# A change to a kernel

A Trainium2 kernel in raw Bass. Each change is traced through the code before it is run; then its result is given, and at the end why.

## The inputs

From the reference program:

~~~python
kernel_name = 'mk_early_fusion_embed_d1_tok_img768_r4_867a82'
~~~

The reference program's inputs, by name, type and shape:

~~~text
x: float32 [32, 3, 96, 96]
x_txt: int32 [32, 128]
L0_tok_stem_w: float32 [96, 3, 4, 4]
L0_tok_stem_b: float32 [96]
L0_tok_bn1_g: float32 [96]
L0_tok_bn1_b: float32 [96]
L0_tok_bn1_m: float32 [96]
L0_tok_bn1_v: float32 [96]
L0_tok_off_w: float32 [32, 96, 4, 4]
L0_tok_off_b: float32 [32]
L0_tok_dcn_w: float32 [192, 96, 4, 4]
L0_tok_dcn_b: float32 [192]
L0_tok_bn2_g: float32 [192]
L0_tok_bn2_b: float32 [192]
L0_tok_bn2_m: float32 [192]
L0_tok_bn2_v: float32 [192]
L0_txt_weight: float32 [50257, 192]
L0_attn_Wq: float32 [192, 192]
L0_attn_bq: float32 [192]
L0_attn_Wk: float32 [192, 192]
L0_attn_bk: float32 [192]
L0_attn_Wv: float32 [192, 192]
L0_attn_bv: float32 [192]
L0_attn_Wo: float32 [192, 192]
L0_attn_bo: float32 [192]
L0_ffn_w1: float32 [512, 192, 16]
L0_ffn_w2: float32 [192, 512, 16]
~~~

## The kernel

This version passes the check below. Parts that the changes do not touch are left out, as marked.

~~~python
from contextlib import ExitStack
import concourse.bass as bass
from concourse import mybir
ALU = mybir.AluOpType
ACT = mybir.ActivationFunctionType
F32 = mybir.dt.float32
F32R = mybir.dt.float32r
BF16 = mybir.dt.bfloat16
I32 = mybir.dt.int32
AX_X = mybir.AxisListType.X
P = 128
B = 32
D = 192
# ... lines 14 to 16 left out
TAPS = K * K
HS = 24
PIX = HS * HS
HO = 6
VIS = HO * HO
TXT = 128
TOK = VIS + TXT
ROWS = TOK // 2
PAIRS = B // 2
# ... lines 26 to 31 left out
PIXC = ROWC * HS
NPIXC = -(-HS // ROWC)
PADPIX = NPIXC * PIXC
LASTPIX = PIX - (NPIXC - 1) * PIXC
# ... lines 36 to 46 left out
VT = B * VIS // P
OT = ALL // P
class Step:
    def __init__(self, engine, sem, base=0):
        self.engine, self.sem, self.base, self.n = engine, sem, base, 0
    def mark(self, ins):
        ins.then_inc(self.sem, 1)
        self.n += 1
        return self.n
    def after(self, n):
        self.engine.wait_ge(self.sem, self.base + n)
    def run(self, ins):
        self.after(self.mark(ins))
def memories(nc, stack):
    def sb(name, shape, dt=F32):
        return stack.enter_context(nc.sbuf_tensor(name, shape, dt))
    def ps(name, shape):
        return stack.enter_context(nc.psum_tensor(name, shape, F32))
    def sem(name):
        return stack.enter_context(nc.semaphore(name))
# ... lines 67 to 78 left out
        sb, ps, sem = memories(nc, stack)
        self.pix_neg = sb("pixel_neg", [P, NPIXC + 1])
        self.ident = front.ident
        self.rows = sb("deform_rows", [P, 2, D])
# ... lines 83 to 112 left out
class Text:
    GROUP = 4
    PACED = 12
    CHUNKS = B // GROUP
    STEPS = 3 + GROUP + 1 + GROUP + 1
    def __init__(self, nc, stack, txt_scr, table, room):
        sb, ps, sem = memories(nc, stack)
        self.txt_scr, self.table = txt_scr, table
# ... lines 121 to 126 left out
        self.idx_in, self.emb_in = sem("text_index_in"), [sem(f"text_in{c}") for c in range(self.CHUNKS)]
        self.step, self.ready = sem("text_step"), sem("text_ready")
        self.out = [sem(f"text_out{u}") for u in range(2)]
    def form(self, nc, dve, c):
# ... lines 131 to 147 left out
        nc.vector.tensor_tensor(q, e, q, ALU.add).then_inc(self.ready, 1)
    def gather(self, pool, b):
        pool.indirect_dma_start(self.emb[:, b, :], None, self.table,
                                bass.IndirectOffsetOnAxis(self.idx[:, b:b + 1], 0)).then_inc(self.emb_in[b // self.GROUP], 16)
    def store(self, engine, c):
        engine.wait_ge(self.ready, c + 1)
# ... lines 154 to 156 left out
def fold_norms(nc, dve, s, pow_done, vec, std, inv, half, shift):
# ... lines 158 to 160 left out
    dve.wait_ge(pow_done, 1)
# ... lines 162 to 169 left out
def stem_phase(nc, c, patches, stem_w, vec_in, ident_in, inv, shift, hT_all, by_pixel, room, pixel_out, pix_scr, text, txt_idx):
    UP = P // 2
    K1 = PATCH + 1
    with ExitStack() as stack:
        sb, ps, sem = memories(nc, stack)
# ... lines 175 to 180 left out
        ident = sb("stem_identity", [P, P])
        turned = ps("stem_turned", [P, 512])
# ... lines 183 to 193 left out
        block = stack.enter_context(nc.Block())
        @block.sync
        def _(sp):
# ... lines 197 to 200 left out
            sp.dma_start(ident[:], ident_in).then_inc(vectors_in, 16)
            def load(p, u):
                for i in range(2):
                    sp.dma_start(patch[u][UP * i:UP * i + PATCH, 0:PIX],
                                 patches[:, bass.ds(2 * p + i, 1), :].rearrange("p b n -> p (b n)")
                                 ).then_inc(patch_in[u], 16)
# ... lines 207 to 218 left out
            for p in range(PAIRS - RING):
                turn(p // RING, p % RING)
                for dst, src, done in c.loads[p:p + 1] if p < c.FIRST else ():
                    sp.dma_start(dst, src).then_inc(done, 16)
# ... lines 223 to 225 left out
        def _(pool):
            pool.memset(half[:, :], -0.5).then_inc(zeroed, 1)
            pool.memset(w_rows[:], 0.0).then_inc(zeroed, 1)
            pool.dma_start(text.idx[:, :], txt_idx).then_inc(text.idx_in, 16)
            pool.wait_ge(zeroed, 2)
            pool.wait_ge(bn, 1)
            pool.tensor_tensor(inv[0:C1, :], std[0:C1, :], half[0:C1, :], ALU.pow).then_inc(bn_pow, 1)
            pool.wait_ge(text.idx_in, 16)
            for p in range(text.PACED):
                pool.wait_ge(pix_done, 2 * p + 2)
                text.gather(pool, p)
        @block.vector
        def _(dve):
# ... lines 239 to 248 left out
            nc.vector.tensor_copy(w[:, 0:C1], turned[:, 0:C1]).then_inc(w_ready, 1)
            nc.vector.tensor_copy(w[:, C1:P], turned[:, 0:P - C1]).then_inc(w_ready, 1)
            def pair(t, u):
                p = RING * t + u
                for i in range(2):
                    dve.wait_ge(chan_read, 2 * p + i + 1)
                    y = hT_all[0:C1, bass.ds((2 * p + i) * PIX, PIX)]
                    nc.vector.scalar_tensor_tensor(y, y, SLOPE, y, ALU.mult, ALU.max).then_inc(chan_ready, 1)
                for i in range(2):
                    dve.wait_ge(pix_read, 2 * p + i + 1)
                    y = by_pixel[u][0:PIXC, i, :]
                    nc.vector.scalar_tensor_tensor(y, y, SLOPE, y, ALU.mult, ALU.max).then_inc(pix_ready, 1)
            with dve.Fori(0, PAIRS // RING) as t:
                for u in range(RING):
                    pair(t, u)
        @block.tensor
        def _(pe):
            pe.wait_ge(w_scaled, 4)
            nc.tensor.transpose(turned[:, 0:C1], w_rows[0:C1].rearrange("p i k -> p (i k)"),
                                ident[0:C1, 0:C1]).then_inc(w_turned, 1)
            pe.wait_ge(w_ready, 2)
            def pair(t, u, first=False):
                p = RING * t + u
                pe.wait_ge(patch_in[u], 32 * t + 32)
                x = [patch[u][UP * i:UP * (i + 1), :] for i in range(2)]
                of = [w[UP * i:UP * (i + 1), :] for i in range(2)]
                for h in range(2):
                    for i in range(2):
                        if h == 0 and not first:
                            pe.wait_ge(chan_read, 2 * p + i - 1)
                        last = nc.tensor.matmul(chan[:, i, h, 0:PIX // 2], of[i],
                                                x[i][:, h * PIX // 2:(h + 1) * PIX // 2], start=True, stop=True)
                        if h == 1:
                            last.then_inc(chan_done, 1)
                for part in range(NPIXC):
                    for i in range(2):
                        if part == 0 and not first:
                            pe.wait_ge(pix_read, 2 * p + i - 1)
                        last = nc.tensor.matmul(pix[0:PIXC, i, part * C1:(part + 1) * C1],
                                                x[i][:, part * PIXC:(part + 1) * PIXC],
                                                of[i][:, 0:C1], start=True, stop=True)
                        if part == NPIXC - 1:
                            last.then_inc(pix_done, 1)
            for u in range(RING):
                pair(0, u, u == 0)
            with pe.Fori(1, PAIRS // RING) as t:
                for u in range(RING):
                    pair(t, u)
        @block.scalar
        def _(act):
            def pair(t, u, first=False):
                p = RING * t + u
                for i in range(2):
                    act.wait_ge(chan_done, 2 * p + i + 1)
                    y = hT_all[0:C1, bass.ds((2 * p + i) * PIX, PIX)].rearrange("p (h n) -> p h n", h=2)
                    nc.scalar.activation(y, chan[0:C1, i, :, 0:PIX // 2], ACT.Copy).then_inc(chan_read, 1)
                for i in range(2):
                    act.wait_ge(pix_done, 2 * p + i + 1)
                    if i == 0 and not first:
                        act.wait_ge(pixel_out[u], 32 * t)
                    nc.scalar.activation(by_pixel[u][0:PIXC, i, :], pix[0:PIXC, i, 0:NPIXC * C1],
                                         ACT.Copy).then_inc(pix_read, 1)
            for u in range(RING):
                pair(0, u, True)
            with act.Fori(1, PAIRS // RING) as t:
                for u in range(RING):
                    pair(t, u)
def offset_phase(nc, c, inv, shift, hT_all, pixel_out, room, pos_scr, text, chunks):
# ... lines 317 to 319 left out
    with ExitStack() as stack:
        sb, ps, sem = memories(nc, stack)
# ... lines 322 to 325 left out
        pos = room[:, 0:GI * VIS]
# ... lines 327 to 333 left out
        block = stack.enter_context(nc.Block())
        @block.sync
        def _(sp):
            for n in chunks:
                text.store(sp, n)
            sp.wait_ge(pos_ready, 1)
            for g in range(NG):
                sp.dma_start(pos_scr[g * GI:(g + 1) * GI, :].rearrange("b (c n) -> c b n", n=VIS),
                             pos[g * C2:(g + 1) * C2, :].rearrange("c (b n) -> c b n", n=VIS)).then_inc(pos_out, 16)
            for u in range(RING):
                sp.wait_ge(pixel_out[u], 32 * (PAIRS // RING))
            sp.wait_ge(pos_out, 16 * NG)
        @block.scalar
        def _(act):
            for dst, src, done in c.loads[c.FIRST:]:
                act.dma_start(dst, src).then_inc(done, 16)
            act.wait_ge(c.attend_in, c.attend_count)
            for raw, high, low in zip(c.raw, c.high, c.low):
                nc.scalar.activation(high[:], raw[:, 0:2, :], ACT.Copy).then_inc(w_high, 1)
                nc.scalar.activation(low[:, 1, :], raw[:, 2, :], ACT.Copy).then_inc(w_high, 1)
        @block.gpsimd
        def _(pool):
            pool.memset(ones[:], 1.0).then_inc(ones_set, 1)
            pool.wait_ge(ones_set, 1)
            pool.memset(c.ones_row[D1:P, :], 1.0).then_inc(ones_set, 1)
            for b in range(text.PACED, 2 * text.PACED):
                text.gather(pool, b)
        @block.tensor
        def _(pe):
            pe.wait_ge(c.offset_in, 64)
            taps = hT_all[0:C1, :].rearrange("p (b i r j s) -> p r s b i j", b=B, i=HO, r=K, j=HO, s=K)
            for kk in range(TAPS):
                for g in range(NG):
                    last = nc.tensor.matmul(acc[g * C2:(g + 1) * C2, 0:GI * VIS], w[0:C1, kk, :],
                                            taps[:, kk // K, kk % K, g * GI:(g + 1) * GI],
                                            start=(kk == 0), stop=(kk == TAPS - 1))
            last.then_inc(conv_done, 1)
            pe.wait_ge(ones_set, 1)
            pe.wait_ge(diag_ready, 4)
            for j in range(4):
                last = nc.tensor.matmul(spread[:, j * C1:(j + 1) * C1], ones[0:C1, :], diag[0:C1, j, :],
                                        start=True, stop=True)
            last.then_inc(spread_ready, 1)
        @block.vector
        def _(dve):
            dve.wait_ge(c.offset_in, 64)
            for j in range(4):
                of = (inv, shift)[j // 2]
                nc.vector.tensor_scalar(diag[0:C1, j, :], c.ident[0:C1, 0:C1], of[0:C1, j % 2 + 1:j % 2 + 2], None,
                                        ALU.mult).then_inc(diag_ready, 1)
            for n in chunks:
                text.form(nc, dve, n)
# ... lines 386 to 398 left out
            nc.vector.scalar_tensor_tensor(pos[:, :], acc[:, 0:GI * VIS], bias[:, 0:1], base[:, :],
                                           ALU.add, ALU.add).then_inc(pos_ready, 1)
            dve.wait_ge(spread_ready, 1)
            nc.vector.tensor_copy(c.rows[:], spread[:, 0:2 * D].rearrange("p (j d) -> p j d", j=2)
                                  ).then_inc(rows_ready, 1)
            dve.wait_ge(rows_ready, 1)
def sample_phase(nc, c, front, spare, pos_scr, pix_scr, samp_all, text, chunks):
    S2 = SAMPLES // 2
    with ExitStack() as stack:
        sb, ps, sem = memories(nc, stack)
        neg = c.pix_neg
        pos = [front.room[:, u * 2 * SAMPLES:(u + 1) * 2 * SAMPLES] for u in range(2)]
        h = [y[:].rearrange("p a n -> p (a n)")[:, 0:NPIXC * C1] for y in (front.x, front.xn)]
# ... lines 412 to 423 left out
        block = stack.enter_context(nc.Block())
        @block.sync
        def _(sp):
            def load(b, u):
                sp.dma_start(pos[u][0:PIXC, :], pos_scr[bass.ds(b, 1), :].rearrange("a n -> (a n)")
                             .partition_broadcast(PIXC)).then_inc(pos_in[u], 16)
            for u in range(2):
                load(u, u)
            for n in chunks:
                text.store(sp, n)
            with sp.Fori(1, B // 2) as t:
                for u in range(2):
                    sp.wait_ge(dist, 2 * t + u - 1)
                    load(2 * t + u, u)
        @block.gpsimd
        def _(pool):
            def load(b, u):
                pool.dma_start(h[u][0:PIXC, :], pix_scr[bass.ds(b, 1), :, :].rearrange("b p n -> p (b n)")
                               ).then_inc(h_in[u], 16)
            for u in range(2):
                load(u, u)
            for b in range(2 * text.PACED, B):
                text.gather(pool, b)
            with pool.Fori(1, B // 2) as t:
                for u in range(2):
                    pool.wait_ge(product, 2 * t + u - 1)
                    load(2 * t + u, u)
        @block.vector
        def _(dve):
            def weigh(t, u, first):
                s = Step(dve, clipped, 2 * (2 * t + u))
                dve.wait_ge(dist, 2 * t + u + 1)
                s.mark(nc.vector.tensor_scalar(hx[u][0:PIXC, :], hx[u][0:PIXC, :], 1.0, 1.0, ALU.min, ALU.subtract))
                s.run(nc.vector.tensor_scalar(dy[u][0:PIXC], dy[u][0:PIXC], 1.0, 1.0, ALU.min, ALU.subtract))
                if not first:
                    dve.wait_ge(product, 2 * t + u - 1)
                nc.vector.tensor_tensor(wt[0:PIXC, u], dy[u][0:PIXC],
                                        hx[u][0:PIXC, :].rearrange("p (a n) -> p a n", a=1)
                                        .to_broadcast([PIXC, NPIXC, SAMPLES]), ALU.mult).then_inc(weights, 1)
            for n in chunks:
                text.form(nc, dve, n)
            for u in range(2):
                weigh(0, u, True)
            with dve.Fori(1, B // 2) as t:
                for u in range(2):
                    weigh(t, u, False)
        @block.scalar
        def _(act):
# ... lines 472 to 482 left out
            def store(t, u):
                act.wait_ge(product, 2 * t + u + 1)
                nc.scalar.activation(
                    samp_all[0:C1, :, bass.ds((2 * t + u) * VIS, VIS)],
                    acc[0:C1, u, :, 0:S2].rearrange("p h (k n) -> p h k n", n=VIS), ACT.Copy).then_inc(stored, 1)
            distances(0, 0, True)
            distances(0, 1, True)
            with act.Fori(1, B // 2) as t:
# ... lines 491 to 495 left out
        @block.tensor
        def _(pe):
            def image(t, u, first):
                pe.wait_ge(h_in[u], 16 * t + 16)
                pe.wait_ge(weights, 2 * t + u + 1)
                if not first:
                    pe.wait_ge(stored, 2 * t + u - 1)
                for half in range(2):
                    for part in range(NPIXC):
                        rows = PIXC if part < NPIXC - 1 else LASTPIX
                        last = nc.tensor.matmul(acc[0:C1, u, half, 0:S2], h[u][0:rows, part * C1:(part + 1) * C1],
                                                wt[0:rows, u, part, half * S2:(half + 1) * S2],
                                                start=(part == 0), stop=(part == NPIXC - 1))
                last.then_inc(product, 1)
            for u in range(2):
                image(0, u, True)
# ... lines 512 to 518 stand in the diff
        acc = ps("deform_acc", [P, 4, 512])
        product = sem("deform_product")
        step = sem("deform_step")
        tok_ready = sem("deform_ready")
        tok_out = sem("deform_out")
        block = stack.enter_context(nc.Block())
        @block.sync
        def _(sp):
# ... lines 527 to 537 stand in the diff
            for t in range(VT):
                if t >= 4:
                    pe.wait_ge(step, 3 * (t - 4) + 1)
                for kk in range(TAPS):
                    last = nc.tensor.matmul(acc[:, t % 4, 0:D], samp_all[0:C1, kk, t * P:(t + 1) * P],
                                            w[0:C1, kk, :], start=(kk == 0), stop=(kk == TAPS - 1))
                last.then_inc(product, 1)
        @block.vector
        def _(dve):
            rows = c.rows
            s = Step(dve, step)
            for t in range(VT):
                dve.wait_ge(product, t + 1)
                y = tok[:, t, :]
                s.run(nc.vector.tensor_tensor(y, acc[:, t % 4, 0:D], rows[:, 0, :], ALU.mult))
                s.run(nc.vector.tensor_tensor(y, y, rows[:, 1, :], ALU.add))
                s.run(nc.vector.scalar_tensor_tensor(y, y, SLOPE, y, ALU.mult, ALU.max))
# ... lines 555 to 560 stand in the diff
    s.after(4)
    dve.sem_inc(held, 1)
    for n in range(4):
        last = s.mark(nc.vector.bn_aggr(mv[0:ROWS, n, :], stats[0:ROWS, n, :]))
    s.after(last)
    s.mark(nc.vector.tensor_scalar(ve[0:ROWS, :], mv[0:ROWS, :, 1], EPS, None, ALU.add))
def layer_rest(nc, dve, s, pow_done, pow_count, x, xn, mv, ve, rstd, tmp):
    s.n = LN_VAR
    dve.wait_ge(pow_done, pow_count)
    s.run(nc.vector.tensor_tensor(tmp[0:ROWS, :], rstd[0:ROWS, :], rstd[0:ROWS, :], ALU.mult))
    s.run(nc.vector.tensor_tensor(tmp[0:ROWS, :], tmp[0:ROWS, :], ve[0:ROWS, :], ALU.mult))
    s.run(nc.vector.tensor_scalar(tmp[0:ROWS, :], tmp[0:ROWS, :], -0.5, 1.5, ALU.mult, ALU.add))
    s.run(nc.vector.tensor_tensor(rstd[0:ROWS, :], rstd[0:ROWS, :], tmp[0:ROWS, :], ALU.mult))
    for n in range(4):
        last = nc.vector.tensor_scalar(xn[0:ROWS, n, 0:D], x[0:ROWS, n, :], mv[0:ROWS, n, 0:1],
                                       rstd[0:ROWS, n:n + 1], ALU.subtract, ALU.mult)
        if n < 3:
            s.mark(last)
# ... lines 579 to 584 stand in the diff
    def __init__(self, nc, stack):
        sb, ps, sem = memories(nc, stack)
        self.room = sb("spline_front", [P, self.ROOM])
        self.n, self.t, self.a, self.b = (self.room[:, k * 4 * HID:(k + 1) * 4 * HID] for k in range(4))
        self.ident = sb("identity_all", [P, P])
        self.x = sb("spline1_x", [P, 4, D])
        self.xn = sb("spline1_xn", [P, 4, 2 * D0])
        self.stats, self.mv = sb("spline1_stats", [P, 4, 6]), sb("spline1_mv", [P, 4, 2])
        self.ve, self.rstd, self.tmp, self.minus_half = (sb(f"spline1_{k}", [P, 4]) for k in ("ve", "rstd", "tmp", "half"))
        self.bias1, self.bias2, self.fold = sb("spline1_offset", [P, self.S1]), sb("spline2_offset", [P, 4]), sb("spline_fold", [P, 3])
# ... lines 595 to 600 stand in the diff
            sem(f"spline_{k}") for k in ("s_ready", "n_ready", "fold_ready", "t_ready"))
        self.a2_ready, self.b_ready, self.b2_ready = (sem(f"spline_{k}") for k in ("a2_ready", "b_ready", "b2_ready"))
        self.outer_ready, self.inner_ready, self.v_ready = (sem(f"spline_{k}") for k in ("outer", "inner", "v_ready"))
# ... lines 604 to 607 left out
    def numbers(self, pool):
        pool.memset(self.minus_half[:, :], -0.5).then_inc(self.half_set, 1)
        for n, v in enumerate((-6.0, -4.0, -2.0)):
            pool.memset(self.fold[:, n:n + 1], v).then_inc(self.fold_set, 1)
    def load(self, engine, h_scr, t):
        engine.dma_start(self.x[0:ROWS], h_scr[bass.ds(t * PT, PT), :].rearrange("(n p) d -> p n d", p=ROWS)
                         ).then_inc(self.x_in, 16)
    def power(self, pool, t):
        pool.wait_ge(self.ln, LN_STEPS * t + LN_VAR)
        pool.tensor_tensor(self.rstd[0:ROWS, :], self.ve[0:ROWS, :], self.minus_half[0:ROWS, :], ALU.pow
                           ).then_inc(self.pow_done, 1)
    def double(self, pool, t):
# ... lines 620 to 625 stand in the diff
    def norm_out(self, nc, dve, t, first=False):
        if not first:
            dve.wait_ge(self.xT_ready, t)
        layer_rest(nc, dve, Step(dve, self.ln, LN_STEPS * t), self.pow_done, t + 1, self.x, self.xn, self.mv, self.ve,
                   self.rstd, self.tmp).then_inc(self.xn_ready, 1)
    def turn(self, nc, pe, xT, t, first=False):
        pe.wait_ge(self.xn_ready, t + 1)
# ... lines 633 to 635 left out
        for i in range(2):
            for n in range(4):
                last = nc.tensor.transpose(xT[:, i, n * ROWS:(n + 1) * ROWS],
                                           self.xn[0:ROWS, n, i * D0:(i + 1) * D0], self.ident[0:ROWS, 0:ROWS])
# ... lines 640 to 676 left out
def attend_phase(nc, c, front, a, vis_scr, txt_scr, h_scr, w_raw, w1_in, total_scr, rec_scr):
# ... lines 678 to 684 left out
    with ExitStack() as stack:
        sb, ps, sem = memories(nc, stack)
        (wqh, wkh, wvh), (wql, wkl, wvl) = c.high, c.low
        wo, wo_in = sb("attend_wo", [P, HG, D]), sem("attend_wo_in")
        ident, piecer, maskr = c.ident, c.piecer, c.maskr
        pickr, minus_low, xe = c.pickr, c.minus_low, c.xe
        minus_half = sb("attend_half", [P, 4])
        x = [sb(f"attend_x{u}", [P, 4, D]) for u in range(2)]
        resid = [sb(f"attend_resid{u}", [P, 4, D]) for u in range(2)]
        xn = sb("attend_xn", [P, 4, D])
        stats, mv = sb("attend_stats", [P, 4, 6]), sb("attend_mv", [P, 4, 2])
        ve, rstd, tmp = (sb(f"attend_{k}", [P, 4]) for k in ("ve", "rstd", "tmp"))
        xh, xl, xr = (sb(f"attend_x_{k}", [P, PT], F32R) for k in ("high", "low", "rest"))
# ... lines 698 to 705 left out
        total = [c.rows[:, i, 0:PART] for i in range(2)]
# ... lines 707 to 713 left out
        dve_held, pe_held = sem("attend_dve_held"), sem("attend_pe_held")
        half_set = sem("attend_half_set")
        zeros_set = sem("attend_zeros")
        x_high = sem("attend_x_high")
        x_in = [sem(f"attend_x_in{u}") for u in range(2)]
        resid_in = [sem(f"attend_resid_in{u}") for u in range(2)]
        ln, pow_done, xn_ready = sem("attend_ln"), sem("attend_pow"), sem("attend_xn_ready")
        filled = [sem(f"spare_filled{i}") for i in range(2)]
# ... lines 722 to 730 left out
        block = stack.enter_context(nc.Block())
# ... lines 732 to 737 left out
        def use(t, k):
            n = len(START["X"] + START["Q"] + START["K"] + START["V"]) // 2 - k % 2 + NX // 2 * t + k // 2
            if isinstance(t, int):
                n += t == 0 and k < Y[k % 2]
                past = [j for j in range(NX) if j not in Y] if t == PAIRS else SKIPPED if t == PAIRS - 1 else []
                n -= sum(j < k and j % 2 == k % 2 for j in past)
                n -= sum(j % 2 == k % 2 for j in SKIPPED) if t == PAIRS else 0
# ... lines 745 to 767 stand in the diff
                sp.wait_ge(mix_ready, 2 * t + i + 1)
                sp.dma_start(total_scr[i], mixed[i][DH:P:32, :]).then_inc(total_out[i], 16)
# ... lines 770 to 777 left out
            def inverses_in(t, i):
                sp.wait_ge(rec_out[i], 16 * t + 16)
                for j in range(4):
                    sp.dma_start(spread[i][32 * j:32 * j + 32, :],
# ... lines 782 to 788 stand in the diff
                    sums_out(t, i)
                    sums_in(t, i)
# ... lines 791 to 802 left out
                leave(sp, PAIRS - 2 + u, u)
            for u in range(2):
# ... lines 805 to 811 stand in the diff
                pool.memset(va[u][:, :, :, 0:DH], 0.0).then_inc(zeros_set, 1)
                pool.memset(va[u][:, :, :, DH:32], 1.0).then_inc(zeros_set, 1)
# ... lines 814 to 823 stand in the diff
                front.power(pool, t)
                front.double(pool, t)
        @block.vector
# ... lines 827 to 840 stand in the diff
                dve.wait_ge(by_query, 4 * a + q + 1)
                nc.vector.tensor_reduce(mx[0:ROWS, n, 2 * h:2 * h + 2, 0:HG],
# ... lines 843 to 847 left out
            def low(at, count, dst, high, factor):
                bank, c = at
                cols = dst.shape[-1]
                dve.wait_ge(split, count)
                nc.vector.scalar_tensor_tensor(dst, high.bitcast(F32), factor, xb[:, bank, 0:cols], ALU.mult,
                                               ALU.add).then_inc(emptied[bank], 1)
            def low_x(t, i, at):
                bank, c = at
                dve.wait_ge(x_high, 3 * t + (1, 3)[i])
                dst, high = ((xl, xh), (xr, xr))[i]
                rows, to = ((slice(0, D0), slice(0, D0)), (slice(0, D1), slice(D1, P)))[i]
                nc.vector.tensor_tensor(dst[to, :], xb[rows, bank, 0:PT], high[rows, :].bitcast(F32),
# ... lines 860 to 873 left out
            def residual(tt, u, i, at):
                bank, c = at
                dve.wait_ge(filled[bank], c + 1)
                dve.wait_ge(resid_in[u], 48 * tt + 48)
                if i == 0 and not (isinstance(tt, int) and tt == 0):
# ... lines 879 to 884 left out
            def pair(tt, u, first=False, more=True, more2=True):
                t = 2 * tt + u
                last = isinstance(t, int) and t == PAIRS - 1
                spline = isinstance(t, int) and t == PAIRS - 2
                v = 1 - u
                splits = SPLIT0 + SPLITS * t
                for i in range(2):
# ... lines 892 to 895 left out
                    if i == 1 and more2:
                        norm_in(tt + 1, u)
                    if i == 1 and spline:
                        front.norm_in(nc, dve, 0)
# ... lines 900 to 917 left out
                    if i == 1 and more2:
                        norm_out(tt + 1, u, use(t, X[1]))
                    if i == 1 and spline:
                        front.norm_out(nc, dve, 0, True)
                    if i == 0 and more:
                        low_q(v, 2, use(t, Q[2]), splits + 3)
                    if i == 0 or more:
                        low_max(use(t, MAX[i]), splits + (8 if i == 1 else 4 if more else 1))
# ... lines 926 to 933 stand in the diff
                low_q(0, g, start(START["Q"][g]), g + 1)
            for g in range(HG):
# ... lines 936 to 940 left out
            norm_in(0, 1)
            norm_out(0, 1, start(START["X"][1]))
            pair(0, 0, first=True)
            pair(0, 1)
            with dve.Fori(1, PAIRS // 2 - 1) as tt:
                for u in range(2):
                    pair(tt, u)
            pair(PAIRS // 2 - 1, 0, more2=False)
            pair(PAIRS // 2 - 1, 1, more=False, more2=False)
            n, t, a, b = (y[:, 0:front.S1 * PT] for y in (front.n, front.t, front.a, front.b))
            front.norm_in(nc, dve, 1)
            weigh(PAIRS - 1, 0)
            front.norm_out(nc, dve, 1)
# ... lines 954 to 961 left out
        @block.scalar
        def _(act):
            def turned(i, at):
                bank, c = at
                rows = (D0, D1)[i]
                act.wait_ge(filled[bank], c + 1)
                for dst in ((xh,), (xr, xe))[i]:
                    nc.scalar.activation(dst[0:rows, :], xb[0:rows, bank, 0:PT], ACT.Copy).then_inc(x_high, 1)
            def high(dst, at):
                bank, c = at
                act.wait_ge(filled[bank], c + 1)
                nc.scalar.activation(dst, xb[:, bank, 0:dst.shape[-1]], ACT.Copy).then_inc(split, 1)
            def values(u, i, at):
                bank, c = at
                act.wait_ge(filled[bank], c + 1)
# ... lines 977 to 979 left out
            def mix_out(a, i, at, first):
                bank, c = at
                act.wait_ge(filled[bank], c + 1)
# ... lines 983 to 991 left out
            def pair(tt, u, first=False, more=True, more2=True):
                t = 2 * tt + u
                v = 1 - u
                last = isinstance(t, int) and t == PAIRS - 1
                for i in range(2):
                    expo(2 * t + i, 0)
                    if i == 0:
                        load(act, resid[u], resid_in[u], t)
                        if last:
                            act.wait_ge(front.xn_ready, 1)
                            act.wait_ge(h_out[1], 16)
                            front.load(act, h_scr, 1)
                        if more:
# ... lines 1005 to 1011 stand in the diff
                        act.wait_ge(front.fold_set, 3)
                        act.wait_ge(front.xT_ready, 1)
                        front.positions(nc, act, sc, front.t, 0)
                    elif isinstance(t, int) and t == PAIRS - 3:
                        act.wait_ge(h_out[0], 16)
                        front.load(act, h_scr, 0)
# ... lines 1018 to 1034 left out
            for i in range(2):
                turned(i, start(START["X"][i]))
# ... lines 1037 to 1044 left out
            pair(0, 0, first=True)
            pair(0, 1)
            with act.Fori(1, PAIRS // 2 - 2) as tt:
                for u in range(2):
                    pair(tt, u)
            for u in range(2):
                pair(PAIRS // 2 - 2, u, more2=u == 0)
            pair(PAIRS // 2 - 1, 0, more2=False)
            pair(PAIRS // 2 - 1, 1, more=False, more2=False)
# ... lines 1054 to 1059 left out
        @block.tensor
        def _(pe):
            pe.wait_ge(zeros_set, 5)
            def claim(at):
                bank, c = at
                if not (isinstance(c, int) and c == 0):
                    pe.wait_ge(emptied[bank], c)
                return bank
            def read(*at):
                for bank, c in at:
# ... lines 1070 to 1082 stand in the diff
                y, c = xb[:, bank, 0:PT], slice(g * P, (g + 1) * P)
                nc.tensor.matmul(y, high[:, 0, c], xh[:], start=True, stop=False)
                nc.tensor.matmul(y, high[:, 0, c], xl[:], start=False, stop=False)
                nc.tensor.matmul(y, low[:, 0, c], xh[:], start=False, stop=False)
                nc.tensor.matmul(y, high[:, 1, c], xr[:], start=False, stop=False)
                nc.tensor.matmul(y, low[0:D1 + 2, 1, c], xe[0:D1 + 2, :], start=False,
                                 stop=True).then_inc(filled[bank], 1)
            def values(i, at):
# ... lines 1091 to 1099 left out
                last.then_inc(filled[bank], 1)
            def queries_scores(a, u, i, q, first=False):
# ... lines 1102 to 1104 left out
                for g in range(HG):
                    for k in (k1[u], k2[u]):
                        for j in range(2):
                            r = slice(64 * h + 32 * j, 64 * h + 32 * j + 32)
                            nc.tensor.matmul(sc[0:ROWS, j, g * TOK:(g + 1) * TOK],
                                             q1[u][r, g, i * TOK + n * ROWS:i * TOK + (n + 1) * ROWS],
                                             k[r, g, i * TOK:(i + 1) * TOK],
                                             start=(g == 0 and k is k1[u]), stop=False)
# ... lines 1113 to 1123 left out
            def keys_scores(a, u, i, c, most, first=False):
                if not (first and c == 0):
                    pe.wait_ge(exped, 2 * a + c)
                for g in range(HG):
                    for k in (k1[u], k2[u]):
                        for j in range(4):
                            r = slice(32 * j, 32 * j + 32)
                            nc.tensor.matmul(tp[0:ROWS, j, g * TOK:(g + 1) * TOK],
                                             k[r, g, i * TOK + c * ROWS:i * TOK + (c + 1) * ROWS],
                                             q1[u][r, g, i * TOK:(i + 1) * TOK],
                                             start=(g == 0 and k is k1[u]), stop=False)
# ... lines 1135 to 1143 left out
            def turn_max(a, at):
                bank = claim(at)
                pe.wait_ge(doubled, a + 1)
                for n in range(2):
                    last = nc.tensor.transpose(xb[:, bank, n * ROWS:(n + 1) * ROWS],
                                               mx[0:ROWS, n, :, :].rearrange("p j g -> p (j g)"),
                                               ident[0:ROWS, 0:ROWS])
                last.then_inc(filled[bank], 1)
            def mix(a, u, i, c, at):
# ... lines 1153 to 1160 left out
                if c == 1:
                    last.then_inc(filled[bank], 1)
            def project_out(a, i, at):
# ... lines 1164 to 1170 left out
                last.then_inc(filled[bank], 1)
# ... lines 1172 to 1179 left out
            def pair(tt, u, first=False, more=True):
# ... lines 1181 to 1250 left out
def spline_phase(nc, front, a, h_scr, hid_scr, out, w_raw, w1_in):
# ... lines 1252 to 1263 left out
    with ExitStack() as stack:
        sb, ps, sem = memories(nc, stack)
# ... lines 1266 to 1281 left out
        bias2, x, xn = front.bias2, front.x, front.xn
# ... lines 1283 to 1294 left out
        xn_ready, twice, xT_ready = front.xn_ready, front.twice, front.xT_ready
# ... lines 1296 to 1304 left out
        block = stack.enter_context(nc.Block())
        @block.sync
        def _(sp):
            def reload(t):
                sp.wait_ge(xn_ready, t)
                front.load(sp, h_scr, t)
            def leave(t):
                for m in range(MC):
                    sp.wait_ge(emptied, MC * t + m + 1)
                    sp.dma_start(hid_scr[:, m, bass.ds(t * PT, PT)], hid[m][:]).then_inc(hid_out[m], 16)
            def load_x(q, u):
                sp.dma_start(x2[u], hid_scr[:, :, bass.ds(q * P, P)]).then_inc(x2_in[u], 16)
            def load_h(q, u):
                sp.dma_start(h[u], h_scr[bass.ds(q * P, P), :]).then_inc(h_in[u], 16)
# ... lines 1319 to 1329 left out
            sp.wait_ge(xn_ready, PAIRS)
# ... lines 1331 to 1339 left out
            def move_h(q, u, more=True):
                sp.wait_ge(y_ready, q + 1)
                sp.dma_start(out[bass.ds(q * P, P), :], y[u]).then_inc(y_out[u], 16)
# ... lines 1343 to 1364 left out
        def _(pool):
            with pool.Fori(2, PAIRS) as t:
                front.power(pool, t)
                front.double(pool, t)
        @block.vector
        def _(dve):
# ... lines 1371 to 1388 left out
            def take2(q, u, i):
# ... lines 1390 to 1392 left out
                for dst, n, v in ((f_high[i], n_[u][:, 0:SPLIT], v_high[u][:].bitcast(F32)),
                                  (f_low[i], n_[u][:, 0:SPLIT], v_low[u][:].bitcast(F32)),
                                  (f_rest[i], n_[u][:, SPLIT:C2_], b_[u][:, SPLIT:C2_])):
                    nc.vector.scalar_tensor_tensor(dst[:], n, MAGIC + i, v, ALU.is_equal, ALU.mult).then_inc(f_ready, 1)
# ... lines 1397 to 1469 left out
        def _(act):
# ... lines 1471 to 1563 left out
        def _(pe):
# ... lines 1565 to 1611 left out
            with pe.Fori(1, PAIRS - 2) as k:
# ... lines 1613 to 1617 left out
            with pe.Fori(1, OT // 2) as tt:
# ... lines 1619 to 1621 left out
def program(nc, a, out):
    def scratch(name, *shape):
        return nc.dram_tensor(name, shape, F32, kind="Internal").ap()
    txt_scr = scratch("txt_scr", B * TXT, D)
    pos_scr = scratch("pos_scr", B, 2 * SAMPLES)
    pix_scr = scratch("pix_scr", B, PIXC, NPIXC * C1)
    vis_scr = scratch("vis_scr", B * VIS, D)
    h_scr = scratch("h_scr", ALL, D)
    hid_scr = scratch("hid_scr", P, HID // P, ALL)
    with ExitStack() as stack:
        sb, ps, sem = memories(nc, stack)
        w1_in = sem("spline1_w_in")
        front = SplineFront(nc, stack)
        with ExitStack() as early:
# ... lines 1636 to 1638 left out
            w_dcn = flat[:, 0:TAPS * D].rearrange("p (k d) -> p k d", d=D)
            text = Text(nc, early, txt_scr, a["table"], flat[:, TAPS * D:])
            c.more = ((w_dcn[0:C1], a["dcn_w"], c.dcn_in),)
            tokens(nc, c, text, w_dcn, a, front, pos_scr, pix_scr, vis_scr)
            attend_phase(nc, c, front, a, vis_scr, txt_scr, h_scr, w_raw, w1_in, scratch("total_scr", 2, 4, HG * TOK),
                         scratch("rec_scr", 2, 4, HG * TOK))
        spline_phase(nc, front, a, h_scr, hid_scr, out.rearrange("b n d -> (b n) d"), w_raw, w1_in)
def tokens(nc, c, text, w_dcn, a, front, pos_scr, pix_scr, vis_scr):
    room = front.room
    with ExitStack() as outer:
        sb = memories(nc, outer)[0]
        inv, shift = sb("norm_scale", [P, 3]), sb("norm_shift", [P, 3])
        with ExitStack() as stack:
# ... lines 1652 to 1657 left out
            stem_phase(nc, c, a["patches"], a["stem_w"], a["norm_vec"], a["identity"], inv, shift, hT_all,
                       by_pixel, room[:, RING * n:], pixel_out, pix_scr, text, a["txt_idx"])
            offset_phase(nc, c, inv, shift, hT_all, pixel_out, room[:, RING * (n + PADPIX):], pos_scr, text, (0,))
        with ExitStack() as stack:
# ... lines 1662 to 1668 stand in the diff
    def rep(*v):
        v = np.stack([np.asarray(x) for x in v])
        return np.broadcast_to(v[None], (P,) + v.shape)
# ... lines 1672 to 1678 left out
    def chunks(w):
# ... lines 1680 to 1685 left out
    def biased(w, b):
        r = chunks(w)
# ... lines 1688 to 1692 left out
    to = np.arange(32)[:, None, None] + 32 * np.arange(3)[:, None]
# ... lines 1694 to 1708 left out
    return {
# ... lines 1710 to 1730 left out
        "off_grid": np.tile(grid.reshape(2 * TAPS, VIS), (4, 8)),
# ... lines 1732 to 1745 left out
~~~

## The check

Each version is built for the chip and then run in the instruction-level simulator with its race detector on. The run must end, and the outputs must be finite and agree with the reference within bounds. A version can fail by a data race, a semaphore race, a deadlock, NaN or inf, wrong values, a read of memory that it has not written, or a refusal by the build. The simulator fills memory that was never written with NaN and refuses most reads of bytes that still belong to an earlier tile. The race detector takes semaphore waits and drains, with what follows from them, as order. Queue order serves between TensorE's matmuls and transposes, except in the row-tile case below; on another engine it does not order a compute instruction's write after an earlier compute instruction's read, whatever the distance. It also counts as data races, when nothing orders them, two engines on one PSUM bank and 32-partition quadrant, reads included; two matmuls from different row tiles of one tiling mode into one bank and quadrant; and two Pool instructions in which different Q7 cores both read or both write the same 16 partitions, the cores being counted from each operand's start partition. A wait on an engine's compute instruction covers its earlier compute instructions. Most reads of SBUF or PSUM bytes last written under another tensor's name are refused, padding included.

## Change 1, to the kernel above

~~~diff
--- before.py
+++ after.py
@@ -512,7 +512,7 @@
             with pe.Fori(1, B // 2) as t:
                 for u in range(2):
                     image(t, u, False)
-def deform_phase(nc, c, w, samp_all, vis_scr, text, chunks):
+def deform_phase(nc, c, front, w, samp_all, vis_scr, text, chunks):
     with ExitStack() as stack:
         sb, ps, sem = memories(nc, stack)
         tok = sb("deform_tokens", [P, VT, D])
@@ -527,11 +527,19 @@
             for t in range(VT):
                 sp.wait_ge(tok_ready, t + 1)
                 sp.dma_start(vis_scr[t * P:(t + 1) * P, :], tok[:, t, :]).then_inc(tok_out, 16)
+                if t == 1:
+                    sp.wait_ge(tok_out, 16)
+                    sp.wait_ge(text.out[0], 16)
+                    front.first_load(sp, vis_scr, text.txt_scr)
                 if t < len(chunks):
                     text.store(sp, chunks[t])
             sp.wait_ge(tok_out, 16 * VT)
             for u in range(2):
                 sp.wait_ge(text.out[u], 16 * (text.CHUNKS // 2))
+        @block.gpsimd
+        def _(pool):
+            front.numbers(pool)
+            front.first_power(pool)
         @block.tensor
         def _(pe):
             pe.wait_ge(c.dcn_in, 16)
@@ -555,6 +563,10 @@
                 dve.sem_inc(tok_ready, 1)
                 if t < len(chunks):
                     text.form(nc, dve, chunks[t])
+                if t == 5:
+                    front.first_norm_in(nc, dve)
+                if t == 6:
+                    front.first_norm_out(nc, dve)
 def layer_stats(nc, dve, s, held, x, stats, mv, ve):
     for n in range(4):
         s.mark(nc.vector.bn_stats(stats[0:ROWS, n, :], x[0:ROWS, n, :]))
@@ -579,6 +591,14 @@
     return last
 LN_VAR = 9
 LN_STEPS = 16
+def pair_rows(engine, vis_scr, txt_scr, dst, done, t):
+    b, rest = bass.ds(2 * t, 2), ROWS - VIS
+    vis = vis_scr.rearrange("(b v) d -> v b d", v=VIS)
+    txt = txt_scr.rearrange("(b v) d -> v b d", v=TXT)
+    even, odd = dst[:, 0:4:2, :], dst[:, 1:4:2, :]
+    engine.dma_start(even[0:VIS], vis[:, b, :]).then_inc(done, 16)
+    engine.dma_start(even[VIS:ROWS], txt[0:rest, b, :]).then_inc(done, 16)
+    engine.dma_start(odd[0:ROWS], txt[rest:TXT, b, :]).then_inc(done, 16)
 class SplineFront:
     S1 = 6
     ROOM = 4 * 4 * HID
@@ -595,6 +615,8 @@
         self.dve_held, self.pool_held = sem("spline1_dve_held"), sem("spline1_pool_held")
         self.const_in, self.half_set, self.fold_set = sem("spline_const_in"), sem("spline1_half_set"), sem("spline_fold_set")
         self.x_in = sem("spline1_x_in")
+        self.first_in, self.first_ln, self.first_pow, self.first_held, self.first_ready = (
+            sem(f"first_{k}") for k in ("in", "ln", "pow", "held", "ready"))
         self.ln, self.pow_done, self.xn_ready, self.twice = (sem(f"spline1_{k}") for k in ("ln", "pow", "xn_ready", "twice"))
         self.xT_ready = sem("spline1_xT_ready")
         self.s_ready, self.n_ready, self.fold_ready, self.t_ready = (
@@ -620,6 +642,19 @@
         pool.wait_ge(self.xn_ready, t + 1)
         pool.sem_inc(self.pool_held, 1)
         pool.tensor_copy(self.xn[0:ROWS, :, D:2 * D0], self.xn[0:ROWS, :, D0:D]).then_inc(self.twice, 1)
+    def first_load(self, engine, vis_scr, txt_scr):
+        pair_rows(engine, vis_scr, txt_scr, self.x, self.first_in, 0)
+    def first_power(self, pool):
+        pool.wait_ge(self.half_set, 1)
+        pool.wait_ge(self.first_ln, LN_VAR)
+        pool.tensor_tensor(self.rstd[0:ROWS, :], self.ve[0:ROWS, :], self.minus_half[0:ROWS, :], ALU.pow
+                           ).then_inc(self.first_pow, 1)
+    def first_norm_in(self, nc, dve):
+        dve.wait_ge(self.first_in, 48)
+        layer_stats(nc, dve, Step(dve, self.first_ln), self.first_held, self.x, self.stats, self.mv, self.ve)
+    def first_norm_out(self, nc, dve):
+        layer_rest(nc, dve, Step(dve, self.first_ln), self.first_pow, 1, self.x, self.xn, self.mv, self.ve,
+                   self.rstd, self.tmp).then_inc(self.first_ready, 1)
     def norm_in(self, nc, dve, t):
         dve.wait_ge(self.x_in, 16 * t + 16)
         layer_stats(nc, dve, Step(dve, self.ln, LN_STEPS * t), self.dve_held, self.x, self.stats, self.mv, self.ve)
@@ -745,23 +780,15 @@
             return k % 2, n
         def start(k):
             return k % 2, k // 2
-        vis = vis_scr.rearrange("(b v) d -> v b d", v=VIS)
-        txt = txt_scr.rearrange("(b v) d -> v b d", v=TXT)
         def load(engine, dst, done, t):
-            b = bass.ds(2 * t, 2)
-            rest = ROWS - VIS
-            even, odd = dst[:, 0:4:2, :], dst[:, 1:4:2, :]
-            engine.dma_start(even[0:VIS], vis[:, b, :]).then_inc(done, 16)
-            engine.dma_start(even[VIS:ROWS], txt[0:rest, b, :]).then_inc(done, 16)
-            engine.dma_start(odd[0:ROWS], txt[rest:TXT, b, :]).then_inc(done, 16)
+            pair_rows(engine, vis_scr, txt_scr, dst, done, t)
         def leave(engine, t, u):
             engine.wait_ge(h_ready, 2 * t + 2)
             engine.dma_start(h_scr[bass.ds(t * PT, PT), :].rearrange("(n p) d -> p n d", p=ROWS),
                              h2[u][0:ROWS]).then_inc(h_out[u], 16)
         @block.sync
         def _(sp):
-            for u in range(2):
-                load(sp, x[u], x_in[u], u)
+            load(sp, x[1], x_in[1], 1)
             sp.dma_start(wo[:], a["wo"]).then_inc(wo_in, 16)
             sp.dma_start(w_raw[:], a["w1"].rearrange("p i (h r) o -> p (i h) (r o)", h=2)).then_inc(w1_in, 16)
             def sums_out(t, i):
@@ -782,7 +809,6 @@
                                  rec_scr[i, j:j + 1, :].rearrange("a n -> (a n)").partition_broadcast(32)
                                  ).then_inc(spread_in[i], 16)
             front.consts(sp, a)
-            sp.wait_ge(xn_ready, 1)
             load(sp, x[0], x_in[0], 2)
             with sp.Fori(0, PAIRS - 1) as t:
                 for i in range(2):
@@ -805,7 +831,6 @@
                 sp.wait_ge(h_out[u], 16 * (PAIRS // 2))
         @block.gpsimd
         def _(pool):
-            front.numbers(pool)
             pool.memset(minus_half[:, :], -0.5).then_inc(half_set, 1)
             pool.memset(mx[:], 0.0).then_inc(zeros_set, 1)
             for u in range(2):
@@ -814,10 +839,10 @@
             pool.wait_ge(half_set, 1)
             pool.wait_ge(zeros_set, 5)
             def pair(t):
-                pool.wait_ge(ln, LN_STEPS * t + LN_VAR)
+                pool.wait_ge(ln, LN_STEPS * (t - 1) + LN_VAR)
                 pool.tensor_tensor(rstd[0:ROWS, :], ve[0:ROWS, :], minus_half[0:ROWS, :], ALU.pow).then_inc(pow_done, 1)
-            pair(0)
-            with pool.Fori(1, PAIRS) as t:
+            pair(1)
+            with pool.Fori(2, PAIRS) as t:
                 pair(t)
             pool.wait_ge(front.half_set, 1)
             for t in range(2):
@@ -827,14 +852,13 @@
         def _(dve):
             dve.wait_ge(zeros_set, 5)
             def norm_in(tt, u):
-                dve.wait_ge(x_in[u], 48 * tt + 48)
-                layer_stats(nc, dve, Step(dve, ln, LN_STEPS * (2 * tt + u)), dve_held, x[u], stats, mv, ve)
+                dve.wait_ge(x_in[u], 48 * tt + 48 * u)
+                layer_stats(nc, dve, Step(dve, ln, LN_STEPS * (2 * tt + u - 1)), dve_held, x[u], stats, mv, ve)
             def norm_out(tt, u, turned):
                 t = 2 * tt + u
-                if turned is not None:
-                    bank, c = turned
-                    dve.wait_ge(filled[bank], c + 1)
-                layer_rest(nc, dve, Step(dve, ln, LN_STEPS * t), pow_done, t + 1, x[u], xn, mv, ve, rstd,
+                bank, c = turned
+                dve.wait_ge(filled[bank], c + 1)
+                layer_rest(nc, dve, Step(dve, ln, LN_STEPS * (t - 1)), pow_done, t, x[u], xn, mv, ve, rstd,
                            tmp).then_inc(xn_ready, 1)
             def maximum(a, q):
                 n, h = divmod(q, 2)
@@ -926,8 +950,6 @@
                     if i == 0 and more:
                         for g in range(HG):
                             low_k(v, g, use(t, K_[g]), splits + 5 + g)
-            norm_in(0, 0)
-            norm_out(0, 0, None)
             for j in range(2):
                 low_x(0, j, start(START["X"][j]))
             for g in range(HG):
@@ -1005,7 +1027,7 @@
                             for j in range(2):
                                 turned(j, use(t, X[j]))
                     elif more2:
-                        act.wait_ge(xn_ready, t + 2)
+                        act.wait_ge(xn_ready, t + 1)
                         load(act, x[v], x_in[v], t + 3)
                     elif last:
                         act.wait_ge(front.const_in, 32)
@@ -1070,13 +1092,15 @@
                     pe.wait_ge(emptied[bank], c + 1)
             def turn_x(t, i, at):
                 d, rows = ((0, D0), (D0, D1))[i]
-                if i == 0:
-                    pe.wait_ge(xn_ready, t + 1)
+                first = isinstance(t, int) and t == 0
+                if i == 0 and not first:
+                    pe.wait_ge(xn_ready, t)
+                y = front.xn if first else xn
                 bank = claim(at)
                 pe.sem_inc(pe_held, 1)
                 for n in range(4):
                     last = nc.tensor.transpose(xb[0:rows, bank, n * ROWS:(n + 1) * ROWS],
-                                               xn[0:ROWS, n, d:d + rows], ident[0:ROWS, 0:ROWS])
+                                               y[0:ROWS, n, d:d + rows], ident[0:ROWS, 0:ROWS])
                 last.then_inc(filled[bank], 1)
             def project(high, low, g, at):
                 bank = claim(at)
@@ -1662,7 +1686,7 @@
             sb, ps, sem = memories(nc, stack)
             samp_all = sb("samples", [P, TAPS, B * VIS])
             sample_phase(nc, c, front, text.spare, pos_scr, pix_scr, samp_all, text, (1,))
-            deform_phase(nc, c, w_dcn, samp_all, vis_scr, text, range(2, text.CHUNKS))
+            deform_phase(nc, c, front, w_dcn, samp_all, vis_scr, text, range(2, text.CHUNKS))
 def layouts(i):
     import numpy as np
     f32 = np.float32
~~~

### Trace

**Step 1. Inventory.**
- `deform_phase` gains `front`.
- Its sync block: at `t == 1`, waits on `tok_out` and `text.out[0]`, then three DMAs from `vis_scr` and `txt_scr` into `front.x`, semaphore `first_in`.
- New Pool block: `front.numbers` (`minus_half`, `fold`) and `first_power` (`rstd`).
- Its vector block: `first_norm_in` at t = 5, `first_norm_out` at t = 6.
- `pair_rows` is moved to module level; five `first_*` semaphores are added.
- `attend_phase`: the load of pair 0, `pair(0)`, `norm_in(0, 0)`, `norm_out(0, 0, None)` and the sync wait on `xn_ready` go. The counts of `ln`, `pow_done`, `xn_ready` and `x_in[0]` shift by one pair. `turn_x` at t = 0 reads `front.xn`.
- `tokens` passes `front`.

**Step 2. Sizes and rows.** VT = 32·36/128 = 9, so t runs 0 to 8; `chunks` is range(2, 8), six entries. Pair 0 is batches 0 and 1. Its visual rows are 0 to 71 of `vis_scr`, all inside token tile 0 (rows 0 to 127). Its text is batches 0 and 1, inside text chunk 0 (four batches). So `first_load` must follow the DMA of tile 0 and the store of chunk 0.

**Step 3. Does `sp.wait_ge(tok_out, 16)` prove that tile 0 landed?** The sync queue by hand:
- t = 0: wait `tok_ready` 1, DMA tile 0 with `then_inc(tok_out, 16)`, then `text.store(sp, 2)`.
- t = 1: wait `tok_ready` 2, DMA tile 1 with `then_inc(tok_out, 16)`, then `sp.wait_ge(tok_out, 16)`.

Both DMAs are issued before the wait, and both raise the same semaphore; its final value from them is 32. No line between them waits for tile 0: `tok_ready` comes from Vector, and `tok[:, t, :]` has a separate slot per t, so Vector needs no store to have finished. `text.store` waits on `ready`, which says nothing of `tok_out`. The Trainium skill's DMA page says that a semaphore shared by two DMAs in flight can reach a count through the later one's engine completions, and that completion is not FIFO per issuing engine. The wait for 16 can be met by tile 1's increments, or by a mixture such as 8 and 8. Only 32 would speak for both. This is a wait that different increments can meet.

**Step 4. What follows in data.** The next instruction reads `vis[:, b, :]` rows 0 to 71 from DRAM, written by tile 0's DMA. Nothing else orders that read after the write. The same fault therefore also leaves a DRAM read after write unordered, as a consequence of the ambiguous wait.

**Step 5. Is `text.out[0]` ambiguous in the same way?** Chunk 0's store belongs to `offset_phase`, and chunk 2's store is already issued at t = 0. Whether chunk 0's completion precedes chunk 2's issue depends on a wait in `form` before its buffer is reused; those lines, 131 to 147 and 154 to 156, are left out. The unseen lines cannot decide this one, so no finding rests on it.

**Step 6. Is `front.x` free in `deform_phase`?** `sample_phase` uses `front.x` and `front.xn` as `h`, read by its tensor block. That block ends before the next one opens, and the later write is under the same tensor name. The printed deform code reads neither. The first norm waits `first_in` 48, which is all three loads. Those cover even slots in partitions 0 to 35 and 36 to 81, and odd slots in 0 to 81: every row of ROWS = 82.

**Step 7. First norm counts.** `layer_stats` marks 4 + 4 + 1 = 9 = `LN_VAR`. Pool waits `half_set` 1 and `first_ln` 9, then raises `first_pow`. `layer_rest` sets n = 9, waits `first_pow` 1, runs to 13, marks three more to 16, and the last instruction raises `first_ready`. The Pool `pow` has SBUF operands only. `minus_half` is set by the memset whose semaphore is waited on. Vector at t = 5 waits for a load that needs only `tok_ready` 2, so there is no cycle: sync at t = 1 waits for nothing that Vector delivers after t = 5.

**Step 8. Attend, pair 0.** `turn_x(0)` reads `front.xn[0:82, n, 0:192]`, written across D = 192 columns in the preceding block; the block boundary carries that order. No `xn_ready` wait is needed there. `front.xn` is rewritten by `front.norm_out(…, 0, True)` only in pair PAIRS − 2, after waits on `filled` that follow those early transposes. `front.x` is reloaded only at PAIRS − 3.

**Step 9. Attend counts.**
- t = 1: `norm_in(0, 1)` waits `x_in[1]` 48, base LN_STEPS·0; Pool `pair(1)` waits 9; `norm_out` waits `pow_done` 1 and raises `xn_ready` to 1; `turn_x(1)` waits 1.
- t = 2: `x_in[0]` 48·1 + 0 = 48, the first load into `x[0]`; Pool waits 25; `pow_done` 2; PE waits 2.
- t = 3: `x_in[1]` 96, `pow_done` 3.
- t = 15: Pool waits 16·14 + 9 = 233, `pow_done` 15, `xn_ready` 15.

The scalar reload of `x[v]` with pair t + 3 waits `xn_ready` t + 1, which is the norm of pair t + 1, the last reader of that buffer. The removed sync wait guarded `x[0]` against the norm of pair 0, which no longer reads it. These shifts agree.

**Step 10. Moved Pool work.** `front.numbers` is no longer run in attend, while `pool.wait_ge(front.half_set, 1)` and `act.wait_ge(front.fold_set, 3)` remain. The semaphores belong to `front` and hold 1 and 3 from the earlier block. Both waits pass.

**Step 11. Weighing.** The attend renumbering holds. The fault is `sp.wait_ge(tok_out, 16)` after two outstanding DMAs on `tok_out`. It is structural, since no schedule orders tile 0's increments before tile 1's issue. It is met in `deform_phase`, before anything in attend. The semaphore's ambiguity comes first, and the unordered read of `vis_scr` is its consequence. The forecast is a semaphore race, with a reported data race on `vis_scr` as the nearest alternative.

Verdict before the run: it fails with a semaphore race (chance of passing: 13 in 100).

### Result

The version failed with a semaphore race.

~~~text
SemaphoreRace: SP (I-1285) waits for semaphore $189 deform_out >= 16, which can be met by SP (I-1279) (incremented it to 16) and also by SP (I-1283) (incremented it to 32): on hardware the wait may pass after either.
~~~

## Trying a fix

Step 3 found this. The message's I-1279 and I-1283 are the stores of tiles 0 and 1, raising deform_out to 16 and 32; both precede the wait. A repair must count both. Waiting for 32 does so in place; tile 2 is issued afterwards.

~~~diff
--- before.py
+++ after.py
@@ -529,5 +529,5 @@
                 sp.dma_start(vis_scr[t * P:(t + 1) * P, :], tok[:, t, :]).then_inc(tok_out, 16)
                 if t == 1:
-                    sp.wait_ge(tok_out, 16)
+                    sp.wait_ge(tok_out, 32)
                     sp.wait_ge(text.out[0], 16)
                     front.first_load(sp, vis_scr, text.txt_scr)
~~~

At 32 both issued stores must be complete, and every later increment of tok_out follows the wait in the sync queue, so the read of vis_scr is ordered too. No deadlock arises, because both stores are already issued. The remaining risk is text.out[0] at 16 with chunk 2's store issued: it is likely safe through a buffer-reuse wait in the left-out lines of form. The attend counts agree, so a pass is expected. Chance of passing: 86 in 100.

The patched version passed the check.

The run confirms that 32 removes the race and that no second fault shows; it was not run on a chip. The patch cures the fault with slightly more order than the loads need: they also wait for tile 1's store, so that overlap is given up. "A repair must count both" is false: waiting before tile 1's issue would serve. The forecast guessed at left-out lines for `text.out[0]`; the pass agrees but does not show the wait.

## Why change 1 failed

The rule is in the message and in the Trainium skill's DMA page: two DMAs in flight on one semaphore can reach a count before the earlier one has fully landed. A chip could be harmed (not run), since `front.first_load` reads rows of tile 0, possibly stale. The earlier kernel waited only for the total of all nine stores, 144, which has one meaning.

The trace in hindsight. The forecast was right, by the true cause; step 3 decided it.

Step 8 has two false words. "`front.x` is reloaded only at PAIRS − 3": `if last:` also runs `front.load(act, h_scr, 1)`, in pair PAIRS − 1. `front.xn` rewritten "only in pair PAIRS − 2": `front.norm_out(nc, dve, 1)` rewrites it again later. Both extra accesses come later still, so the finding stands.

Step 7 says that the load "needs only `tok_ready` 2" of Vector. At t = 0 the sync queue also runs `text.store(sp, 2)`, which waits `ready` 3, raised by Vector's `text.form` at t = 0. That too comes before t = 5, so there is still no cycle.

Step 5 rested on left-out lines and rightly stayed open. The patched version keeps `sp.wait_ge(text.out[0], 16)` where it was and passed, so the detector finds that wait unambiguous; likely a left-out wait holds chunk 2's store until chunk 0's has completed. The attend counts of step 9 recount correctly.

To carry over. When a change adds a wait part-way through a series of DMAs that share one semaphore, check whether a later DMA is already issued with nothing that made it wait for the earlier one's completion; if so, a partial count does not prove that the earlier one landed.
